# Eight extra staging slots for the first weight and activation fetches, laid over the transposed-probability buffer, with a reordered start and tail of the schedule

A Trainium2 kernel in raw Bass, reviewed for correctness before it was run.

## The reference

~~~python
import numpy as np
import jax
import jax.numpy as jnp
def _softmax(x, axis=-1):
    return jax.nn.softmax(x, axis=axis)
def _gelu(x):
    return jax.nn.gelu(x, approximate=True)
def _silu(x):
    return jax.nn.silu(x)
def _sigmoid(x):
    return jax.nn.sigmoid(x)
def _layernorm(x, axis=-1, eps=1e-05):
    m = jnp.mean(x, axis=axis, keepdims=True)
    v = jnp.var(x, axis=axis, keepdims=True)
    return (x - m) / jnp.sqrt(v + eps)
def _scatter_add(tgt, idx, src, axis=0):
    return tgt.at[idx].add(src)
def _segment_sum(src, seg, n):
    return jax.ops.segment_sum(src, seg, n)
kernel_name = 'mk_seq_postln_d1_jaxref_r8_14a54f'
def setup_inputs(seed: int=0):
    np.random.seed(seed)
    _w = jnp.asarray
    def _L0_attn_setup():
        import jax, jax.numpy as jnp
        import numpy as np
        HIDDEN = 512
        NUM_HEADS = 32
        NUM_KV_HEADS = 8
        HEAD_DIM = 128
        key = jax.random.key(seed)
        k0, k1, k2, k3, k4 = jax.random.split(key, 5)
        B, S = (1, 256)
        s = 0.02
        return {'hidden_states': jax.random.normal(k0, (B, S, HIDDEN), dtype=jnp.float32), 'Wq': jax.random.normal(k1, (HIDDEN, NUM_HEADS * HEAD_DIM), dtype=jnp.float32) * s, 'Wk': jax.random.normal(k2, (HIDDEN, NUM_KV_HEADS * HEAD_DIM), dtype=jnp.float32) * s, 'Wv': jax.random.normal(k3, (HIDDEN, NUM_KV_HEADS * HEAD_DIM), dtype=jnp.float32) * s, 'Wo': jax.random.normal(k4, (NUM_HEADS * HEAD_DIM, HIDDEN), dtype=jnp.float32) * s}
    _L0_attn_in = _L0_attn_setup()
    def _L0_ffn_setup():
        import jax, jax.numpy as jnp
        import numpy as np
        def sparsemax(z):
            E = z.shape[-1]
            z_sorted = -jnp.sort(-z, axis=-1)
            z_cum = jnp.cumsum(z_sorted, axis=-1)
            k = jnp.arange(1, E + 1, dtype=z.dtype)
            support = 1.0 + k * z_sorted > z_cum
            k_z = jnp.sum(support, axis=-1, keepdims=True)
            tau_sum = jnp.take_along_axis(z_cum, k_z.astype(jnp.int32) - 1, axis=-1)
            tau = (tau_sum - 1.0) / k_z.astype(z.dtype)
            return jnp.maximum(z - tau, 0.0)
        key = jax.random.key(seed)
        ks = jax.random.split(key, 6)
        B, S, D_IN, D_OUT, E, R = (8, 256, 512, 512, 8, 16)
        x = jax.random.normal(ks[0], (B, S, D_IN), dtype=jnp.float32)
        W_base = jax.random.normal(ks[1], (D_OUT, D_IN), dtype=jnp.float32) * D_IN ** (-0.5)
        b_base = jax.random.normal(ks[2], (D_OUT,), dtype=jnp.float32) * 0.01
        W_router = jax.random.normal(ks[3], (E, D_IN), dtype=jnp.float32) * D_IN ** (-0.5)
        b_router = jnp.zeros((E,), dtype=jnp.float32)
        lora_A = jax.random.normal(ks[4], (E, D_IN, R), dtype=jnp.float32) * D_IN ** (-0.5)
        lora_B = jnp.zeros((E, R, D_OUT), dtype=jnp.float32)
        return {'x': x, 'W_base': W_base, 'b_base': b_base, 'W_router': W_router, 'b_router': b_router, 'lora_A': lora_A, 'lora_B': lora_B}
    _L0_ffn_in = _L0_ffn_setup()
    _d = {'L0_attn_hidden_states': _L0_attn_in['hidden_states'], 'L0_attn_Wq': _L0_attn_in['Wq'], 'L0_attn_Wk': _L0_attn_in['Wk'], 'L0_attn_Wv': _L0_attn_in['Wv'], 'L0_attn_Wo': _L0_attn_in['Wo'], 'L0_ffn_W_base': _L0_ffn_in['W_base'], 'L0_ffn_b_base': _L0_ffn_in['b_base'], 'L0_ffn_W_router': _L0_ffn_in['W_router'], 'L0_ffn_b_router': _L0_ffn_in['b_router'], 'L0_ffn_lora_A': _L0_ffn_in['lora_A'], 'L0_ffn_lora_B': _L0_ffn_in['lora_B']}
    _x0 = _d['L0_attn_hidden_states']
    _d['L0_attn_hidden_states'] = jax.random.normal(jax.random.fold_in(jax.random.key(seed), 1), (2, 512, 512), dtype=_x0.dtype)
    del _x0
    return _d
def reference(L0_attn_hidden_states, L0_attn_Wq, L0_attn_Wk, L0_attn_Wv, L0_attn_Wo, L0_ffn_W_base, L0_ffn_b_base, L0_ffn_W_router, L0_ffn_b_router, L0_ffn_lora_A, L0_ffn_lora_B):
    def _L0_attn_ref(hidden_states, Wq, Wk, Wv, Wo):
        import jax, jax.numpy as jnp
        import numpy as np
        HIDDEN = 512
        NUM_HEADS = 32
        NUM_KV_HEADS = 8
        HEAD_DIM = 128
        B, S, _ = hidden_states.shape
        n_rep = NUM_HEADS // NUM_KV_HEADS
        q = (hidden_states @ Wq).reshape(B, S, NUM_HEADS, HEAD_DIM).transpose(0, 2, 1, 3)
        k = (hidden_states @ Wk).reshape(B, S, NUM_KV_HEADS, HEAD_DIM).transpose(0, 2, 1, 3)
        v = (hidden_states @ Wv).reshape(B, S, NUM_KV_HEADS, HEAD_DIM).transpose(0, 2, 1, 3)
        k = jnp.repeat(k, n_rep, axis=1)
        v = jnp.repeat(v, n_rep, axis=1)
        scale = HEAD_DIM ** (-0.5)
        scores = jnp.einsum('bhqd,bhkd->bhqk', q, k) * scale
        causal = jnp.tril(jnp.ones((S, S), dtype=bool))
        scores = jnp.where(causal[None, None], scores, jnp.float32(-jnp.inf))
        probs = jax.nn.softmax(scores, axis=-1)
        out = jnp.einsum('bhqk,bhkd->bhqd', probs, v)
        out = out.transpose(0, 2, 1, 3).reshape(B, S, NUM_HEADS * HEAD_DIM)
        return out @ Wo
    def _L0_ffn_ref(x, W_base, b_base, W_router, b_router, lora_A, lora_B):
        import jax, jax.numpy as jnp
        import numpy as np
        def sparsemax(z):
            E = z.shape[-1]
            z_sorted = -jnp.sort(-z, axis=-1)
            z_cum = jnp.cumsum(z_sorted, axis=-1)
            k = jnp.arange(1, E + 1, dtype=z.dtype)
            support = 1.0 + k * z_sorted > z_cum
            k_z = jnp.sum(support, axis=-1, keepdims=True)
            tau_sum = jnp.take_along_axis(z_cum, k_z.astype(jnp.int32) - 1, axis=-1)
            tau = (tau_sum - 1.0) / k_z.astype(z.dtype)
            return jnp.maximum(z - tau, 0.0)
        base_out = jnp.einsum('bsd,od->bso', x, W_base) + b_base
        logits = jnp.einsum('bsd,ed->bse', x, W_router) + b_router
        weights = sparsemax(logits)
        h = jnp.einsum('bsd,edr->bser', x, lora_A)
        expert_out = jnp.einsum('bser,bse,ero->bso', h, weights, lora_B)
        return base_out + expert_out
    x = L0_attn_hidden_states
    x = _layernorm(x + _L0_attn_ref(x, L0_attn_Wq, L0_attn_Wk, L0_attn_Wv, L0_attn_Wo), axis=-1)
    x = _layernorm(x + _L0_ffn_ref(x, L0_ffn_W_base, L0_ffn_b_base, L0_ffn_W_router, L0_ffn_b_router, L0_ffn_lora_A, L0_ffn_lora_B), axis=-1)
    return x
_drawn_inputs = setup_inputs
def setup_inputs(seed=0):
    import zlib
    import numpy as np
    out = dict(_drawn_inputs(seed))
    spreads = {'L0_ffn_b_router': (0.0, 0.525), 'L0_ffn_lora_B': (0.0, 0.1)}
    factors = {'L0_attn_Wq': 4.558, 'L0_attn_Wk': 4.49, 'L0_ffn_b_base': 8.0}
    for name, (base, spread) in spreads.items():
        noise = np.random.default_rng([zlib.crc32(name.encode()), seed]).standard_normal(out[name].shape)
        drawn = base * np.exp(spread * noise) if base else spread * noise
        out[name] = jnp.asarray(drawn.astype(out[name].dtype))
    for name, factor in factors.items():
        out[name] = (out[name] * factor).astype(out[name].dtype)
    return out
~~~

## The kernel before

This version passed the check below.

Parts that the change does not touch are left out, as marked.

~~~python
import numpy as np
import concourse.bass as bass
from concourse import mybir
from contextlib import ExitStack
G, B, NI, HG, C = 8, 2, 4, 4, 4
NU, NT = G * B, G * B * NI
SCALE = 128.0 ** -0.5
EPS = 1e-5
NRAW, NWO, NV = 4, 4, 16
TWO15 = 32768.0
BIG = 3.0e38
def v_tile(u, i):
    p, r = divmod(u, 4)
    if u == 0:
        return 0, 4 + i
    if i not in (1, 2):
        return None
    if r == 0:
        return p, 5 + i
    return (p + 1, 2 * r - 3 + i) if p < 3 else None
def v_slot(p, tt):
    return (8 * p + tt) % NV
def loads(u, i):
    g, b = divmod(u, B)
    out = []
    if b == 0 and g < G - 1:
        out += {1: [("wq", g + 1, 0), ("wk", g + 1)], 2: [("wq", g + 1, 1), ("wq", g + 1, 2)], 3: [("wq", g + 1, 3)]}.get(i, [])
    if u % 4 == 0 and i == 3 and u // 4 < 3:
        out += [("wv", u // 4 + 1, k) for k in range(2)]
    if u == NU - 2:
        out += {1: [("wb", 0), ("wb", 1)], 2: [("lb",), ("wra",)], 3: [("wb", 2), ("wb", 3)]}.get(i, [])
    return out
def projections(u, i):
    steps = {0: [("Q", u + 1, 1), ("Q", u + 1, 2)], 1: [("Q", u + 1, 3)], 2: [("Q", u + 2, 0)], 3: [("K", u + 2)]}[i]
    return [x for x in steps if x[1] < NU]
WORK = {"PV": 3, "W": 3, "Q": 12, "K": 12, "Vp": 6, "F": 3}
def shares(others, n):
    total = sum(WORK.get(x[0], 0) for x in others)
    runs, at = [[] for _ in range(n)], 0
    for x in others:
        w = WORK.get(x[0], 0)
        runs[min(n - 1, int(n * (at + w / 2) / total))].append(x)
        at += w
    return runs
def ahead(t, others):
    if t >= NT:
        yield from others
        return
    runs = shares(others, 6)
    if t % NI == 0:
        yield ("S0", t, 0)
        yield from runs[0]
        yield ("exp", t, 0)
        yield ("exp", t, 1)
        yield ("S0", t, 2)
        yield ("inv", t, 0)
        yield from runs[1]
        yield ("exp", t, 2)
        yield ("norm", t, 0)
        yield ("exp", t, 3)
        yield from runs[2]
        yield ("rest", t, 0)
        yield from runs[3]
    else:
        for h in range(HG):
            yield ("S", t, h)
            if h == 2:
                yield ("inv", t, 0)
            yield ("exp", t, h)
            if h == 2:
                yield ("norm", t, 0)
            yield from runs[h]
            if h == 3:
                yield ("rest", t, 0)
    yield ("inv", t, 1)
    yield ("norm", t, 1)
    yield from runs[4]
    yield ("rest", t, 1)
    yield from runs[5]
def plan():
    yield ("consts",)
    first = [("wk", 0)] + [("x", 0, c) for c in range(C)] + [("wq", 0, h) for h in range(HG)]
    first += [("wv", 0, k) for k in range(2)] + [("x", 1, c) for c in range(C)] + [("wo", 0, h) for h in range(HG)]
    for piece in first:
        yield ("fetch", *piece)
    yield ("rows",)
    yield from first[0:6]
    yield ("warm",)
    yield ("K", 0)
    yield ("wq", 0, 1)
    yield ("wq", 0, 2)
    yield ("Q", 0, 0)
    yield ("wq", 0, 3)
    yield ("xmax", 0)
    yield ("Q", 0, 1)
    yield ("wv", 0, 0)
    yield ("wv", 0, 1)
    yield ("x", 1, 0)
    yield ("Q", 0, 2)
    yield ("wmax", 0)
    yield ("S0", 0, 0)
    yield ("x", 1, 1)
    yield ("exp", 0, 0)
    yield ("exp", 0, 1)
    yield ("x", 1, 2)
    yield ("x", 1, 3)
    yield ("Q", 0, 3)
    yield ("xmax", 1)
    yield ("inv", 0, 0)
    yield ("norm", 0, 0)
    yield ("vt", 0)
    yield ("Q", 1, 0)
    yield ("rest", 0, 0)
    yield ("S0", 0, 2)
    yield ("exp", 0, 2)
    yield ("exp", 0, 3)
    yield ("vb", 0)
    yield ("Vp", 0, 0)
    yield ("inv", 0, 1)
    yield ("norm", 0, 1)
    yield ("Vp", 0, 1)
    yield ("rest", 0, 1)
    yield ("wo", 0, 0)
    yield from ahead(1, [("Vp", 0, 2), ("wo", 0, 1), ("K", 1), ("wo", 0, 2), ("Vp", 0, 3), ("wo", 0, 3)])
    for t in range(NT):
        u, i = divmod(t, NI)
        g, b = divmod(u, B)
        late = u == NU - 1
        fill = [("W", t - 1, h) for h in range(HG)] if t else []
        if b == 0 and i == 0 and g:
            fill += [("wo", g, h) for h in range(HG)]
            for h in range(HG):
                yield ("fetch", "wo", g, h)
        fill[0 if i == 1 else len(fill):0 if i == 1 else len(fill)] = projections(u, i)
        if u % 4 == 1 and i == 0 and u // 4 < 3:
            fill[4:4] = [("vt", u // 4 + 1)]
            fill += [("vb", u // 4 + 1)]
        if v_tile(u, i):
            fill += [("Vp", *v_tile(u, i))]
        if u == NU - 2 and i == 3:
            fill = [("st1", 0), ("st1", 1)] + fill + [("ln1", 0), ("zt", 0)]
        pv = [("PV", t, j) for j in range(i + 1)]
        for piece in loads(u, i):
            yield ("fetch", *piece)
        if not late:
            yield from ahead(t + 2, pv + fill)
        elif i < 3:
            if i:
                fill.insert(2, ("F", i - 1))
            yield from ahead(t + 2, pv[0:1] + [("ln1", i + 1)] + fill[0:2] + pv[1:] + fill[2:4] + [("st1", i + 2)] + fill[4:])
            yield ("R", i)
            yield ("sp", i)
            yield ("base", i, 0, C)
            yield ("zt", i + 1)
            if i:
                yield ("fin", i - 1)
            yield ("ht", i)
        else:
            yield ("ln1", i + 1)
            yield from fill[0:2]
            yield ("F", i - 1)
            yield ("PV", t, 0)
            yield ("R", i)
            yield ("sp", i)
            yield ("PV", t, 1)
            yield fill[2]
            yield ("st1", i + 2)
            yield ("PV", t, 2)
            yield fill[3]
            yield ("PV", t, 3)
            yield ("base", i, 0, C)
            yield ("zt", i + 1)
            yield ("fin", i - 1)
            yield ("ht", i)
        yield from loads(u, i)
        if u % 4 == 0 and i == 3 and u // 4 < 3:
            yield ("wmax", u // 4 + 1)
    yield ("ln1", 5)
    yield ("st1", 6)
    for h in range(HG):
        yield ("W", NT - 1, h)
    yield ("ln1", 6)
    yield ("st1", 7)
    yield ("R", 4)
    yield ("zt", 5)
    yield ("sp", 4)
    yield ("F", 3)
    yield ("ln1", 7)
    yield ("base", 4, 0, C)
    yield ("zt", 6)
    yield ("R", 5)
    yield ("ht", 4)
    yield ("sp", 5)
    yield ("base", 5, 0, C)
    yield ("zt", 7)
    yield ("fin", 3)
    yield ("F", 4)
    yield ("R", 6)
    yield ("ht", 5)
    yield ("sp", 6)
# ... lines 201 to 206 left out
    yield ("base", 7, 0, 3)
    yield ("ht", 7)
    yield ("F", 6)
    yield ("base", 7, 3, C)
    yield ("st2", 5)
    yield ("fin", 5)
    yield ("st2", 6)
    yield ("fin", 6)
    yield ("F", 7)
    yield ("st2", 7)
    yield ("fin", 7)
PIECES = ("wk", "x", "wq", "wv", "wo", "wra", "wb", "lb")
def on_dve(name, key):
    if name == "wk":
        return key == (0,)
    if name == "x":
        return key[0] == 0 or key[1] % 2 == 1
    if name == "wq":
        return key[0] == 0 and key[1] % 2 == 0
    if name == "wv":
        return key == (0, 1)
    return name == "wo" and key[0] == 0 and key[1] % 2 == 0
class Seen:
    def __init__(self, engine):
        self.engine, self.most = engine, {}
    def wait_ge(self, sem, n):
        if self.most.get(sem.name, 0) < n:
            self.engine.wait_ge(sem, n)
            self.most[sem.name] = n
def post_ln_block(nc, xT_d, x_d, wq_d, wk_d, wv_d, wo_d, wb_d, wra_d, lb_d, bb_d, br_d, out_d):
    f32, f32r, f16, i32 = mybir.dt.float32, mybir.dt.float32r, mybir.dt.float16, mybir.dt.int32
    ALU, ACT = mybir.AluOpType, mybir.ActivationFunctionType
    ctx = ExitStack()
    with ctx:
        def sb(name, shape, dt=f32):
            return ctx.enter_context(nc.sbuf_tensor(name, shape, dt))
        raw = sb("raw", [128, NRAW * 512 + 32])
        xT = [sb("xT_hi", [128, C, 1024], f32r), sb("xT_lo", [128, C, 1024], f32r)]
        wq = [sb("wq_hi", [128, HG, 512], f32r), sb("wq_lo", [128, HG, 512], f32r)]
        wk = [sb("wk_hi", [128, 512], f32r), sb("wk_lo", [128, 512], f32r)]
        wv = [sb("wv_hi", [128, 1024], f32r), sb("wv_lo", [128, 1024], f32r)]
# ... lines 248 to 268 left out
        bb = sb("bb", [128, 512])
        br = sb("br", [128, 8])
        ik = sb("ik", [128, 8])
        ones8 = sb("ones8", [128, 8])
        mhalf = sb("mhalf", [128, 1])
        st = sb("st", [128, 8, 6])
        mv = sb("mv", [128, 8, 2])
        vs = sb("vs", [128, 8])
        rstd = sb("rstd", [128, 8])
        nmr = sb("nmr", [128, 4])
        hwT = [sb("hwT_hi", [128, 2, 128], f32r), sb("hwT_lo", [128, 2, 128], f32r)]
        bank = [ctx.enter_context(nc.psum_tensor(f"bank{n}", [128, 512], f32)) for n in range(8)]
        zT = wq
        wb = [[x[:, c * 512:(c + 1) * 512] for x in wv] for c in range(2)]
        wb += [[x[:, s, :] for x in wq] for s in (2, 3)]
        sp = raw[:, 0:128].rearrange("p (q n) -> p q n", q=2)
        hw = raw[:, 512:768].rearrange("p (q n) -> p q n", q=2)
        rl = raw[:, 768:1040].rearrange("p (q n) -> p q n", q=2)
        wras = qTs[:, 0, :, 0:2, :].rearrange("p s a n -> p s (a n)")[:, :, 0:544]
        wra = [wras[:, 0, :], wras[:, 1, :]]
        lb = [x[:, :] for x in wk]
        order = list(plan())
        signals = {
            "K": ["K", "kT_hi", "kT_lo"], "Q": ["Q", "qT_hi", "qT_lo"], "Vp": ["Vp", "v_hi", "v_lo"],
            "xmax": ["xmax"], "wmax": ["wmax"], "vt": ["vt", "allmax", "bound", "power", "factor"], "vb": ["vb", "vsc"], "exp": ["exp"], "rows": ["rows", "biases"],
            "st1": ["st1_bn", "st1_mv", "st1_var", "st1"], "ln1": ["ln1"], "zt": ["zt", "zT_hi", "zT_lo", "zb"],
            "R": ["R"], "base": ["base"],
            "sp": ["ra_half", "ra", "sp0", "sp1", "sp2", "sp3", "sp4", "hw"],
            "ht": ["ht", "hwT_hi", "hwT_lo"],
            "consts": ["mask0", "ident0", "mask", "ident", "mhalf", "ones8", "ones1", "ik"],
        }
        number, sems, unit = {}, {}, {}
        def count(kind, *key, by=1):
            if kind not in sems:
                sems[kind], number[kind], unit[kind] = ctx.enter_context(nc.semaphore(f"s_{kind}")), {}, by
            number[kind][key] = len(number[kind]) + 1
        def done(kind, *key):
            return sems[kind], number[kind][key] * unit[kind]
        pieces = {}
        for name, *key in order:
            if name == "fetch":
                n = pieces[tuple(key)] = len(pieces)
                count(f"raw{n % NRAW}", n, by=16)
            elif name in PIECES:
                count("hi", name, *key)
                count("lo_dve" if on_dve(name, tuple(key)) else "lo_pool", name, *key)
            elif name in ("S", "S0"):
                for m in range(1 + (name == "S0")):
                    count("S", key[0], key[1] + m)
                    count("max", key[0], key[1] + m)
                if name == "S0":
                    count("masked", *key)
            elif name == "inv":
                count("ri0", *key)
                count("ri", *key)
            elif name == "norm":
                for h in range(2):
                    count("p_hi", key[0], 2 * key[1] + h)
            elif name == "rest":
                count("p_lo", *key)
                count(f"turned{key[1]}", key[0], by=16)
# ... lines 330 to 356 left out
            else:
                for kind in signals.get(name, ()):
                    count(kind, *key)
        def piece_done(name, *key):
            return done("lo_dve" if on_dve(name, key) else "lo_pool", name, *key)
        free = {"S": [(n, None) for n in (0, 1, 2)], "A": [(n, None) for n in (3, 4, 5, 6, 7)]}
        place, freed = {}, {}
        def take(kind, *step):
            place[step], freed[step] = free[kind].pop(0)
        def give(kind, step, *event):
            free[kind].append((place[step], event))
        for step in order:
# ... lines 369 to 404 left out
            elif name == "ht":
                take("S", *step)
                give("S", step, "hwT_lo", *key)
        def source(name, key):
            if name == "x":
                return xT_d.rearrange("(c p) t -> p c t", p=128)[:, key[1], key[0] * 512:(key[0] + 1) * 512]
# ... lines 411 to 421 left out
                return wra_d.rearrange("(c p) n -> p c n", p=128)
            if name == "wb":
                return wb_d.rearrange("(c p) n -> p c n", p=128)[:, key[0], :]
            return lb_d
        def halves(name, key):
            if name == "x":
                return [t[:, key[1], key[0] * 512:(key[0] + 1) * 512] for t in xT]
            if name == "wk":
                return [t[:, :] for t in wk]
            if name == "wq":
                return [t[:, key[1], :] for t in wq]
            if name == "wv":
                return [t[:, key[1] * 512:(key[1] + 1) * 512] for t in wv]
            if name == "wo":
                return [t[:, (HG * key[0] + key[1]) % NWO, :] for t in wo]
            return wra if name == "wra" else wb[key[0]] if name == "wb" else lb
        def raw_of(name, key, blocks=False):
            cols = 544 if name == "wra" else 512
            at = 512 * (3 if name == "wra" else pieces[(name, *key)] % NRAW)
            r = raw[:, at:at + cols]
            parts = {"wk": C, "wq": C, "wv": 2, "wra": C}.get(name)
            return r.rearrange("p (c n) -> p c n", c=parts) if parts and blocks else r
        def halves_of_probs(t, h):
            w = 128 * (t % NI + 1)
            both = p16[:, h // 2, 0:4 * w].rearrange("p (s h n) -> p s h n", s=2, h=2)
            return both[:, 0, h % 2, :], both[:, 1, h % 2, :]
        def turned_of(t, j, s):
            w = 128 * (t % NI + 1)
            two = 2 * (t % 2)
            x = pT16[:, two:two + 2, 0:4 * w].rearrange("p a (s h n) -> p a s h n", s=2, h=2)
            return x[:, :, s, :, j * 128:(j + 1) * 128]
        def unscale(t):
            p, r = divmod(t // NI, 4)
            return vsc[:, p, 2 + r % 2:3 + r % 2]
        def psum(*step):
            return bank[place[step]]
        block = ctx.enter_context(nc.Block())
        @block.sync
        def _(eng):
            sp_ = Seen(eng)
            for name, *key in order:
                key = tuple(key)
                if name == "fetch":
                    n = pieces[key]
                    if n >= NRAW:
                        sp_.wait_ge(*piece_done(*list(pieces)[n - NRAW]))
                    eng.dma_start(raw_of(key[0], key[1:], True), source(key[0], key[1:])).then_inc(sems[f"raw{n % NRAW}"], 16)
                elif name == "rows":
                    eng.dma_start(bb[:, :], bb_d.rearrange("(a n) -> a n", a=1).to_broadcast([128, 512])).then_inc(sems["bb"], 16)
                    eng.dma_start(br[:, :], br_d.rearrange("(a n) -> a n", a=1).to_broadcast([128, 8])).then_inc(sems["br"], 16)
                    eng.dma_start(y[:, :, :], x_d.rearrange("(k p) n -> p k n", p=128)).then_inc(sems["rows"], 16)
                elif name == "rest":
                    t, q = key
                    cols = 512 * (t % NI + 1)
                    sp_.wait_ge(*done("p_lo", t, q))
                    if t >= 2:
                        sp_.wait_ge(*done("PV", t - 2))
                    eng.dma_start_transpose(
                        pT16[:, 2 * (t % 2) + q, 0:cols].rearrange("p (c n) -> p c n", n=128),
                        p16[:, q, 0:cols]).then_inc(sems[f"turned{q}"], 16)
                elif name == "fin":
                    k, = key
                    sp_.wait_ge(*done("ln2_dve" if k == 7 else "ln2_act", k))
                    eng.dma_start(out_d[k * 128:(k + 1) * 128, :], y[:, k, :]).then_inc(sems["out"], 16)
            eng.wait_ge(sems["out"], 16 * 8)
        @block.gpsimd
        def _(eng):
            pool = Seen(eng)
            for name, *key in order:
                key = tuple(key)
                if name == "consts":
                    eng.memset(mask[:, :], 0.0).then_inc(sems["mask0"], 1)
                    eng.memset(ident[:, :], 0.0).then_inc(sems["ident0"], 1)
                    pool.wait_ge(*done("mask0"))
                    eng.affine_select(out=mask[:, 384:512], in_=mask[:, 384:512], compare_op=ALU.is_ge, fill=-BIG,
                                      base=0, pattern=[[-1, 128]], channel_multiplier=1).then_inc(sems["mask"], 1)
                    pool.wait_ge(*done("ident0"))
                    eng.affine_select(out=ident[:, :], in_=ident[:, :], compare_op=ALU.not_equal, fill=1.0,
                                      base=0, pattern=[[-1, 128]], channel_multiplier=1).then_inc(sems["ident"], 1)
                    eng.memset(mhalf[:, :], -0.5).then_inc(sems["mhalf"], 1)
                    eng.memset(ones8[:, :], 1.0).then_inc(sems["ones8"], 1)
# ... lines 503 to 511 left out
                elif name == "st1":
# ... lines 513 to 518 left out
                    eng.tensor_tensor(out=rstd[:, n:n + 1], in0=vs[:, n:n + 1], in1=mhalf[:, :],
                                      op=ALU.pow).then_inc(sems["st1"], 1)
                elif name == "zt":
                    k, = key
                    pool.wait_ge(*done("bb"))
                    pool.wait_ge(*done("zt", k))
                    eng.tensor_tensor(out=y[:, k, :], in0=y[:, k, :], in1=bb[:, :], op=ALU.add).then_inc(sems["zb"], 1)
                elif name == "st2" or name == "F" and key[0] < 5:
                    k, = key
                    n = k % 4
                    pool.wait_ge(*done("st2_mv", k))
                    eng.tensor_scalar(vs[:, 4 + n:5 + n], mv[:, 4 + n, 1:2], EPS, None, ALU.add).then_inc(sems["st2_var"], 1)
                    pool.wait_ge(*done("st2_var", k))
                    eng.tensor_tensor(out=rstd[:, 4 + n:5 + n], in0=vs[:, 4 + n:5 + n], in1=mhalf[:, :],
                                      op=ALU.pow).then_inc(sems["st2"], 1)
                    if k < 7:
                        pool.wait_ge(*done("st2", k))
                        eng.tensor_scalar(nmr[:, n:n + 1], mv[:, 4 + n, 0:1], -1.0, rstd[:, 4 + n:5 + n], ALU.mult,
                                          ALU.mult).then_inc(sems["nmr"], 1)
        @block.scalar
        def _(eng):
            act = Seen(eng)
            for name, *key in order:
                key = tuple(key)
                if name in PIECES:
                    n = pieces[(name, *key)]
                    hi, lo = halves(name, key)
                    act.wait_ge(*done(f"raw{n % NRAW}", n))
                    if name == "wk" and key[0]:
                        act.wait_ge(*done("K", 2 * key[0] - 1))
                    elif name == "wq" and key[0]:
                        act.wait_ge(*done("Q", 2 * key[0] - 1, key[1]))
                    elif name == "wo" and key[0]:
                        act.wait_ge(*done("W", 8 * key[0] - 1))
                    elif name == "wv" and key[0]:
                        act.wait_ge(*done("Vp", key[0] - 1, 7))
                    elif name == "wra":
                        act.wait_ge(*done("S", 4 * NU - 5, HG - 1))
                    elif name == "wb":
                        act.wait_ge(*(done("Vp", 3, 7) if key[0] < 2 else done("Q", NU - 1, key[0])))
                    elif name == "lb":
                        act.wait_ge(*done("K", NU - 1))
                    eng.activation(hi, raw_of(name, key), ACT.Copy).then_inc(sems["hi"], 1)
                elif name == "K":
                    u, = key
                    act.wait_ge(*done("K", u))
                    if u >= 2:
                        act.wait_ge(*done("S", 4 * u - 5, HG - 1))
                    eng.activation(kTs[:, u % 2, 0, :], psum("K", u)[:, :], ACT.Copy).then_inc(sems["kT_hi"], 1)
                elif name == "Q":
                    u, h = key
                    act.wait_ge(*done("Q", u, h))
                    if u >= 2:
                        act.wait_ge(*done("S", 4 * u - 5, h))
                    eng.activation(qTs[:, u % 2, 0, h, :], psum("Q", u, h)[:, :], ACT.Copy).then_inc(sems["qT_hi"], 1)
                elif name == "Vp":
                    p, tt = key
                    act.wait_ge(*done("Vp", p, tt))
                    old = 8 * p + tt - NV
                    if old >= 0:
                        act.wait_ge(*done("PV", 4 * (2 * (2 * (old // 8) + 1) + old % 8 // 4) + 3))
                    act.wait_ge(*done("vsc", p))
                    eng.activation(v16[:, 0, v_slot(p, tt), :], psum("Vp", p, tt)[:, 0:256], ACT.Copy,
                                   scale=vsc[:, p, tt // 4:tt // 4 + 1]).then_inc(sems["v_hi"], 1)
                elif name == "exp":
                    t, h = key
                    w = 128 * (t % NI + 1)
                    k = 4 * (t % 2) + h
                    act.wait_ge(*done("max", t, h))
                    eng.activation(pr[:, h, 0:w], pr[:, h, 0:w], ACT.Exp, bias=mx[:, k:k + 1], scale=-1.0,
                                   accum_out=rs[:, k:k + 1]).then_inc(sems["exp"], 1)
                elif name == "norm":
                    t, q = key
                    w = 128 * (t % NI + 1)
                    act.wait_ge(*done("ri", t, q))
                    if t:
                        act.wait_ge(*done(f"turned{q}", t - 1))
                    for h in (2 * q, 2 * q + 1):
                        k = 4 * (t % 2) + h
                        eng.activation(halves_of_probs(t, h)[0], pr[:, h, 0:w], ACT.Copy,
                                       scale=ri[:, 1, k:k + 1]).then_inc(sems["p_hi"], 1)
                elif name == "PV" and key[1] == key[0] % NI:
                    t = key[0]
                    act.wait_ge(*done("PV", t))
                    if t >= 2:
                        act.wait_ge(*done("W", t - 2))
                    eng.activation(oT[0][:, t % 2, :], psum("PV", t)[:, :], ACT.Copy, scale=unscale(t)).then_inc(sems["oT_hi"], 1)
                elif name == "zt":
                    k, = key
                    act.wait_ge(*done("zt", k))
                    if k >= 2:
                        act.wait_ge(*done("base", k - 2))
                        act.wait_ge(*done("R", k - 2))
                    else:
                        act.wait_ge(*done("Q", NU - 1, 1))
                    eng.activation(zT[0][:, k % 2, :], psum("zt", k)[:, :], ACT.Copy).then_inc(sems["zT_hi"], 1)
                elif name == "sp":
                    k, = key
                    for piece in list(pieces)[-NRAW:]:
                        act.wait_ge(*piece_done(*piece))
                    act.wait_ge(*done("R", k))
                    eng.activation(rl[:, k % 2, :], psum("R", k)[:, 136:272], ACT.Copy).then_inc(sems["ra_half"], 1)
                elif name == "ht":
                    k, = key
                    act.wait_ge(*done("ht", k))
                    if k >= 2:
                        act.wait_ge(*done("F", k - 2))
                    eng.activation(hwT[0][:, k % 2, :], psum("ht", k)[:, 0:128], ACT.Copy).then_inc(sems["hwT_hi"], 1)
                elif name == "fin" and key[0] < 7:
                    k, = key
                    n = k % 4
                    act.wait_ge(*done("nmr", k))
                    eng.activation(y[:, k, :], y[:, k, :], ACT.Identity, bias=nmr[:, n:n + 1],
                                   scale=rstd[:, 4 + n:5 + n]).then_inc(sems["ln2_act"], 1)
        @block.vector
        def _(eng):
            dve = Seen(eng)
            for name, *key in order:
# ... lines 637 to 660 left out
                elif name == "xmax":
# ... lines 662 to 664 left out
                    eng.tensor_reduce(out=rowmax[:, b:b + 1], in_=xT[0][:, :, b * 512:(b + 1) * 512].bitcast(f32),
                                      axis=mybir.AxisListType.XY, op=ALU.max, apply_absolute_value=True).then_inc(sems["xmax"], 1)
                elif name == "wmax":
                    p, = key
                    for k in range(2):
                        dve.wait_ge(*done("hi", "wv", p, k))
                    if p:
                        dve.wait_ge(*done("vt", p - 1))
                    eng.tensor_reduce(out=rowmax[:, 2:3], in_=wv[0][:, :].bitcast(f32),
                                      axis=mybir.AxisListType.X, op=ALU.max, apply_absolute_value=True).then_inc(sems["wmax"], 1)
                elif name == "vt":
                    p, = key
                    m = 2 if p else 0
                    dve.wait_ge(*done("vt", p))
                    eng.tensor_reduce(
                        out=allmax[:, m:3], in_=psum("vt", p)[0:1, 128 * m:384].rearrange("p (a n) -> p a n", n=128),
# ... lines 681 to 688 left out
                    if p:
                        dve.wait_ge(*done("vb", p - 1))
                    eng.tensor_scalar(factor[:, 2:4], power[:, :], 2.0 ** -20, None, ALU.mult)
                    eng.tensor_scalar(factor[:, 0:2].bitcast(i32), power[:, :].bitcast(i32), -1.0, float(259 << 23), ALU.mult,
                                      ALU.add).then_inc(sems["factor"], 1)
                elif name == "vb":
                    p, = key
                    dve.wait_ge(*done("vb", p))
                    eng.tensor_copy(vsc[:, p, :], psum("vt", p)[:, 384:388]).then_inc(sems["vsc"], 1)
                elif name == "S":
                    t, h = key
# ... lines 700 to 725 left out
                elif name == "inv":
                    t, q = key
                    k = 4 * (t % 2) + 2 * q
                    dve.wait_ge(*done("exp", t, 2 * q + 1))
                    eng.reciprocal(ri[:, 0, k:k + 2], rs[:, k:k + 2]).then_inc(sems["ri0"], 1)
                    dve.wait_ge(*done("ri0", t, q))
# ... lines 732 to 749 left out
                elif name == "W" and key[1] == HG - 1:
# ... lines 751 to 753 left out
                    k = 4 * b + i
                    dve.wait_ge(*(done("y", t - 8) if g else done("rows")))
                    dve.wait_ge(*done("W", t))
                    eng.tensor_tensor(out=y[:, k, :], in0=psum("W", t)[:, :], in1=y[:, k, :], op=ALU.add).then_inc(sems["y"], 1)
# ... lines 758 to 764 left out
                elif name == "ln1":
                    k, = key
                    n = k % 4
                    dve.wait_ge(*done("st1", k))
                    eng.tensor_scalar(y[:, k, :], y[:, k, :], mv[:, n, 0:1], rstd[:, n:n + 1], ALU.subtract,
                                      ALU.mult).then_inc(sems["ln1"], 1)
                elif name == "zt":
                    k, = key
# ... lines 773 to 825 left out
        @block.tensor
        def _(eng):
            pe = Seen(eng)
            half3 = ((0, 0), (0, 1), (1, 0))
            for name, *key in order:
# ... lines 831 to 839 left out
                elif name == "K":
# ... lines 841 to 843 left out
                    xs = [[t[:, c, b * 512:(b + 1) * 512] for t in xT] for c in range(C)]
                    pe.wait_ge(*piece_done("wk", g))
                    for c in range(C):
                        pe.wait_ge(*done("hi", "x", b, c))
                        for w in range(2):
                            eng.matmul(out, wk[w][:, c * 128:(c + 1) * 128], xs[c][0], start=c == 0 and w == 0, stop=False)
                    for c in range(C):
                        pe.wait_ge(*piece_done("x", b, c))
                        made = eng.matmul(out, wk[0][:, c * 128:(c + 1) * 128], xs[c][1], start=False, stop=c == C - 1)
                    made.then_inc(sems["K"], 1)
                elif name == "Q":
                    u, h = key
                    g, b = divmod(u, B)
                    out = psum("Q", u, h)[:, :]
                    pe.wait_ge(*piece_done("wq", g, h))
                    for c in range(C):
                        pe.wait_ge(*piece_done("x", b, c))
                        for w, x in half3:
                            made = eng.matmul(out, wq[w][:, h, c * 128:(c + 1) * 128], xT[x][:, c, b * 512:(b + 1) * 512],
                                              start=c == 0 and w + x == 0, stop=c == C - 1 and w == 1)
                    made.then_inc(sems["Q"], 1)
                elif name == "Vp":
                    p, tt = key
                    out = psum("Vp", p, tt)[:, 0:256]
                    for k in range(2):
                        pe.wait_ge(*piece_done("wv", p, k))
                    for c in range(C):
                        pe.wait_ge(*piece_done("x", tt // 4, c))
                        for x, w in half3:
                            made = eng.matmul(out, xT[x][:, c, tt * 128:(tt + 1) * 128], wv[w][:, c * 256:(c + 1) * 256],
                                              start=c == 0 and w + x == 0, stop=c == C - 1 and x == 1)
                    made.then_inc(sems["Vp"], 1)
                elif name == "S":
                    t, h = key
# ... lines 878 to 895 left out
                elif name == "PV":
# ... lines 897 to 908 left out
                    if j == i:
                        made.then_inc(sems["PV"], 1)
                elif name == "W":
                    t, h = key
                    g = t // NI // B
                    s = (HG * g + h) % NWO
                    pe.wait_ge(*piece_done("wo", g, h))
                    pe.wait_ge(*done("oT_lo", t))
                    for a, w in half3:
# ... lines 918 to 921 left out
                elif name == "vt":
                    p, = key
                    m = 2 if p else 0
                    pe.wait_ge(*done("wmax", p))
                    for k in range(m, 3):
                        if k < 2:
                            pe.wait_ge(*done("xmax", k))
                        made = eng.transpose(psum("vt", p)[0:1, 128 * k:128 * (k + 1)], rowmax[:, k:k + 1], ident[:, :])
                    made.then_inc(sems["vt"], 1)
                elif name == "vb":
                    p, = key
                    pe.wait_ge(*done("ones1"))
                    pe.wait_ge(*done("factor", p))
                    eng.matmul(psum("vt", p)[:, 384:388], ones1[:, :], factor[:, :], start=True, stop=True).then_inc(sems["vb"], 1)
                elif name == "zt":
                    k, = key
                    out = psum("zt", k)
                    pe.wait_ge(*done("ln1", k))
                    for c in range(C):
                        made = eng.transpose(out[:, c * 128:(c + 1) * 128], y[:, k, c * 128:(c + 1) * 128], ident[:, :])
                    made.then_inc(sems["zt"], 1)
                elif name == "base":
                    k, c0, c1 = key
                    pe.wait_ge(*done("zT_lo", k))
                    for c in range(c0, c1):
                        pe.wait_ge(*piece_done("wb", c))
                        for z, w in half3:
                            made = eng.matmul(psum("base", k)[:, :], zT[z][:, k % 2, c * 128:(c + 1) * 128], wb[c][w],
                                              start=c == 0 and z + w == 0, stop=False)
                    if c1 == C:
                        made.then_inc(sems["base"], 1)
                elif name == "R":
                    k, = key
                    out = psum("R", k)[:, 0:272].rearrange("p (a n) -> p a n", a=2)
                    pe.wait_ge(*piece_done("wra"))
                    pe.wait_ge(*done("zT_lo", k))
                    for c in range(C):
# ... lines 959 to 973 left out
def kernel(L0_attn_hidden_states, L0_attn_Wq, L0_attn_Wk, L0_attn_Wv, L0_attn_Wo, L0_ffn_W_base, L0_ffn_b_base,
# ... lines 975 to 989 left out
    args = [nc.dram_tensor(f"in_{n}", a.shape, mybir.dt.from_np(a.dtype), kind="ExternalInput").ap()
            for n, a in arrays.items()]
    args.append(nc.dram_tensor("out", (1024, 512), mybir.dt.float32, kind="ExternalOutput").ap())
# ... lines 993 to 996 left out
~~~

## The change

The change lets the first twelve input pieces be fetched without waiting for conversions. Pieces 4 to 11 land in eight extra 512-column slots carved out of `pT16`, which holds no transposed probabilities yet. Later pieces go back to rotating over the four `raw` slots. The opening schedule takes `x` of the second batch and `K`/`Q` of the next unit earlier. The last attention unit gets hand-placed runs so that router, base and layer-norm work fills its gaps.

~~~diff
--- before.py
+++ after.py
@@ -5,9 +5,9 @@
 G, B, NI, HG, C = 8, 2, 4, 4, 4
 NU, NT = G * B, G * B * NI
 SCALE = 128.0 ** -0.5
 EPS = 1e-5
-NRAW, NWO, NV = 4, 4, 16
+NRAW, NEXTRA, NWO, NV = 4, 8, 4, 16
 TWO15 = 32768.0
 BIG = 3.0e38
 def v_tile(u, i):
     p, r = divmod(u, 4)
@@ -30,9 +30,9 @@
     if u == NU - 2:
         out += {1: [("wb", 0), ("wb", 1)], 2: [("lb",), ("wra",)], 3: [("wb", 2), ("wb", 3)]}.get(i, [])
     return out
 def projections(u, i):
-    steps = {0: [("Q", u + 1, 1), ("Q", u + 1, 2)], 1: [("Q", u + 1, 3)], 2: [("Q", u + 2, 0)], 3: [("K", u + 2)]}[i]
+    steps = {0: [("Q", u + 1, 1), ("Q", u + 1, 2)][u == 0:], 1: [("Q", u + 1, 3)], 2: [("Q", u + 2, 0)], 3: [("K", u + 2)]}[i]
     return [x for x in steps if x[1] < NU]
 WORK = {"PV": 3, "W": 3, "Q": 12, "K": 12, "Vp": 6, "F": 3}
 def shares(others, n):
     total = sum(WORK.get(x[0], 0) for x in others)
@@ -41,13 +41,9 @@
         w = WORK.get(x[0], 0)
         runs[min(n - 1, int(n * (at + w / 2) / total))].append(x)
         at += w
     return runs
-def ahead(t, others):
-    if t >= NT:
-        yield from others
-        return
-    runs = shares(others, 6)
+def ahead(t, runs):
     if t % NI == 0:
         yield ("S0", t, 0)
         yield from runs[0]
         yield ("exp", t, 0)
@@ -79,9 +75,9 @@
     yield from runs[5]
 def plan():
     yield ("consts",)
     first = [("wk", 0)] + [("x", 0, c) for c in range(C)] + [("wq", 0, h) for h in range(HG)]
-    first += [("wv", 0, k) for k in range(2)] + [("x", 1, c) for c in range(C)] + [("wo", 0, h) for h in range(HG)]
+    first += [("x", 1, c) for c in range(C)] + [("wv", 0, k) for k in range(2)] + [("wo", 0, h) for h in range(HG)]
     for piece in first:
         yield ("fetch", *piece)
     yield ("rows",)
     yield from first[0:6]
@@ -92,37 +88,39 @@
     yield ("Q", 0, 0)
     yield ("wq", 0, 3)
     yield ("xmax", 0)
     yield ("Q", 0, 1)
+    yield ("x", 1, 0)
+    yield ("x", 1, 1)
+    yield ("Q", 0, 2)
+    yield ("x", 1, 2)
+    yield ("S0", 0, 0)
+    yield ("x", 1, 3)
+    yield ("exp", 0, 0)
+    yield ("exp", 0, 1)
+    yield ("Q", 0, 3)
+    yield ("inv", 0, 0)
+    yield ("norm", 0, 0)
     yield ("wv", 0, 0)
     yield ("wv", 0, 1)
-    yield ("x", 1, 0)
-    yield ("Q", 0, 2)
-    yield ("wmax", 0)
-    yield ("S0", 0, 0)
-    yield ("x", 1, 1)
-    yield ("exp", 0, 0)
-    yield ("exp", 0, 1)
-    yield ("x", 1, 2)
-    yield ("x", 1, 3)
-    yield ("Q", 0, 3)
-    yield ("xmax", 1)
-    yield ("inv", 0, 0)
-    yield ("norm", 0, 0)
-    yield ("vt", 0)
     yield ("Q", 1, 0)
     yield ("rest", 0, 0)
     yield ("S0", 0, 2)
+    yield ("xmax", 1)
+    yield ("wmax", 0)
     yield ("exp", 0, 2)
     yield ("exp", 0, 3)
-    yield ("vb", 0)
-    yield ("Vp", 0, 0)
+    yield ("K", 1)
+    yield ("vt", 0)
     yield ("inv", 0, 1)
     yield ("norm", 0, 1)
-    yield ("Vp", 0, 1)
+    yield ("Q", 1, 1)
+    yield ("vb", 0)
     yield ("rest", 0, 1)
+    yield ("Vp", 0, 0)
     yield ("wo", 0, 0)
-    yield from ahead(1, [("Vp", 0, 2), ("wo", 0, 1), ("K", 1), ("wo", 0, 2), ("Vp", 0, 3), ("wo", 0, 3)])
+    yield ("wo", 0, 1)
+    yield from ahead(1, shares([("Vp", 0, 1), ("wo", 0, 2), ("Vp", 0, 2), ("wo", 0, 3), ("Vp", 0, 3)], 6))
     for t in range(NT):
         u, i = divmod(t, NI)
         g, b = divmod(u, B)
         late = u == NU - 1
@@ -134,52 +132,59 @@
         fill[0 if i == 1 else len(fill):0 if i == 1 else len(fill)] = projections(u, i)
         if u % 4 == 1 and i == 0 and u // 4 < 3:
             fill[4:4] = [("vt", u // 4 + 1)]
             fill += [("vb", u // 4 + 1)]
+        if i == 1:
+            fill[len(fill) - 2:len(fill) - 2] = loads(u, i)
         if v_tile(u, i):
             fill += [("Vp", *v_tile(u, i))]
-        if u == NU - 2 and i == 3:
-            fill = [("st1", 0), ("st1", 1)] + fill + [("ln1", 0), ("zt", 0)]
         pv = [("PV", t, j) for j in range(i + 1)]
         for piece in loads(u, i):
             yield ("fetch", *piece)
-        if not late:
-            yield from ahead(t + 2, pv + fill)
-        elif i < 3:
-            if i:
-                fill.insert(2, ("F", i - 1))
-            yield from ahead(t + 2, pv[0:1] + [("ln1", i + 1)] + fill[0:2] + pv[1:] + fill[2:4] + [("st1", i + 2)] + fill[4:])
-            yield ("R", i)
-            yield ("sp", i)
-            yield ("base", i, 0, C)
-            yield ("zt", i + 1)
-            if i:
-                yield ("fin", i - 1)
-            yield ("ht", i)
+        if u == NU - 2 and i == 3:
+            yield from ahead(t + 2, shares([("st1", 0), ("st1", 1)] + fill + pv[0:2] + [("ln1", 0)] + pv[2:] + [("zt", 0)], 6))
+        elif not late:
+            yield from ahead(t + 2, shares(pv + fill, 6))
+        elif i == 0:
+            yield from ahead(t + 2, [fill[0:2] + [("ln1", 1)], pv, fill[2:4], [("R", 0), ("st1", 2)], [("base", 0, 0, C)],
+                                     [("sp", 0), ("zt", 1)]])
+        elif i == 1:
+            yield from ahead(t + 2, [fill[0:2] + [("ln1", 2)], pv, fill[2:4], [("ht", 0), ("R", 1), ("st1", 3)],
+                                     [("F", 0), ("base", 1, 0, C)], [("sp", 1), ("zt", 2)]])
+        elif i == 2:
+            yield from fill
+            yield ("ln1", 3)
+            yield from pv
+            yield ("R", 2)
+            yield ("ht", 1)
+            yield ("st1", 4)
+            yield ("sp", 2)
+            yield ("F", 1)
+            yield ("base", 2, 0, C)
+            yield ("zt", 3)
+            yield ("fin", 0)
         else:
-            yield ("ln1", i + 1)
-            yield from fill[0:2]
-            yield ("F", i - 1)
-            yield ("PV", t, 0)
-            yield ("R", i)
-            yield ("sp", i)
-            yield ("PV", t, 1)
-            yield fill[2]
-            yield ("st1", i + 2)
-            yield ("PV", t, 2)
-            yield fill[3]
-            yield ("PV", t, 3)
-            yield ("base", i, 0, C)
-            yield ("zt", i + 1)
-            yield ("fin", i - 1)
-            yield ("ht", i)
-        yield from loads(u, i)
+            yield from fill
+            yield ("ln1", 4)
+            yield ("R", 3)
+            yield ("ht", 2)
+            yield ("st1", 5)
+            yield ("sp", 3)
+            yield ("F", 2)
+            yield from pv
+            yield ("base", 3, 0, C)
+            yield ("zt", 4)
+            yield ("fin", 1)
+            yield ("ht", 3)
+        if i != 1:
+            yield from loads(u, i)
         if u % 4 == 0 and i == 3 and u // 4 < 3:
             yield ("wmax", u // 4 + 1)
     yield ("ln1", 5)
     yield ("st1", 6)
     for h in range(HG):
         yield ("W", NT - 1, h)
+    yield ("fin", 2)
     yield ("ln1", 6)
     yield ("st1", 7)
     yield ("R", 4)
     yield ("zt", 5)
@@ -221,12 +226,14 @@
         return key == (0,)
     if name == "x":
         return key[0] == 0 or key[1] % 2 == 1
     if name == "wq":
-        return key[0] == 0 and key[1] % 2 == 0
+        return key == (0, 0)
     if name == "wv":
         return key == (0, 1)
     return name == "wo" and key[0] == 0 and key[1] % 2 == 0
+def slot(n):
+    return n if n < NRAW + NEXTRA else n % NRAW
 class Seen:
     def __init__(self, engine):
         self.engine, self.most = engine, {}
     def wait_ge(self, sem, n):
@@ -283,8 +290,9 @@
         wb += [[x[:, s, :] for x in wq] for s in (2, 3)]
         sp = raw[:, 0:128].rearrange("p (q n) -> p q n", q=2)
         hw = raw[:, 512:768].rearrange("p (q n) -> p q n", q=2)
         rl = raw[:, 768:1040].rearrange("p (q n) -> p q n", q=2)
+        extra = pT16[:, :, :].rearrange("p a (b n) -> p (a b) n", b=2).bitcast(f32)
         wras = qTs[:, 0, :, 0:2, :].rearrange("p s a n -> p s (a n)")[:, :, 0:544]
         wra = [wras[:, 0, :], wras[:, 1, :]]
         lb = [x[:, :] for x in wk]
         order = list(plan())
@@ -307,9 +315,9 @@
         pieces = {}
         for name, *key in order:
             if name == "fetch":
                 n = pieces[tuple(key)] = len(pieces)
-                count(f"raw{n % NRAW}", n, by=16)
+                count(f"raw{slot(n)}", n, by=16)
             elif name in PIECES:
                 count("hi", name, *key)
                 count("lo_dve" if on_dve(name, tuple(key)) else "lo_pool", name, *key)
             elif name in ("S", "S0"):
@@ -436,10 +444,10 @@
                 return [t[:, (HG * key[0] + key[1]) % NWO, :] for t in wo]
             return wra if name == "wra" else wb[key[0]] if name == "wb" else lb
         def raw_of(name, key, blocks=False):
             cols = 544 if name == "wra" else 512
-            at = 512 * (3 if name == "wra" else pieces[(name, *key)] % NRAW)
-            r = raw[:, at:at + cols]
+            at = slot(pieces[(name, *key)])
+            r = raw[:, 512 * at:512 * at + cols] if at < NRAW else extra[:, at - NRAW, :]
             parts = {"wk": C, "wq": C, "wv": 2, "wra": C}.get(name)
             return r.rearrange("p (c n) -> p c n", c=parts) if parts and blocks else r
         def halves_of_probs(t, h):
             w = 128 * (t % NI + 1)
@@ -462,10 +470,10 @@
             for name, *key in order:
                 key = tuple(key)
                 if name == "fetch":
                     n = pieces[key]
-                    if n >= NRAW:
-                        sp_.wait_ge(*piece_done(*list(pieces)[n - NRAW]))
+                    if n >= NRAW + NEXTRA:
+                        sp_.wait_ge(*piece_done(*list(pieces)[n - NRAW if n >= 2 * NRAW + NEXTRA else n - NRAW - NEXTRA]))
                     eng.dma_start(raw_of(key[0], key[1:], True), source(key[0], key[1:])).then_inc(sems[f"raw{n % NRAW}"], 16)
                 elif name == "rows":
                     eng.dma_start(bb[:, :], bb_d.rearrange("(a n) -> a n", a=1).to_broadcast([128, 512])).then_inc(sems["bb"], 16)
                     eng.dma_start(br[:, :], br_d.rearrange("(a n) -> a n", a=1).to_broadcast([128, 8])).then_inc(sems["br"], 16)
@@ -475,8 +483,11 @@
                     cols = 512 * (t % NI + 1)
                     sp_.wait_ge(*done("p_lo", t, q))
                     if t >= 2:
                         sp_.wait_ge(*done("PV", t - 2))
+                    else:
+                        for piece in list(pieces)[NRAW:NRAW + NEXTRA]:
+                            sp_.wait_ge(*piece_done(*piece))
                     eng.dma_start_transpose(
                         pT16[:, 2 * (t % 2) + q, 0:cols].rearrange("p (c n) -> p c n", n=128),
                         p16[:, q, 0:cols]).then_inc(sems[f"turned{q}"], 16)
                 elif name == "fin":
@@ -542,9 +553,9 @@
                 key = tuple(key)
                 if name in PIECES:
                     n = pieces[(name, *key)]
                     hi, lo = halves(name, key)
-                    act.wait_ge(*done(f"raw{n % NRAW}", n))
+                    act.wait_ge(*done(f"raw{slot(n)}", n))
                     if name == "wk" and key[0]:
                         act.wait_ge(*done("K", 2 * key[0] - 1))
                     elif name == "wq" and key[0]:
                         act.wait_ge(*done("Q", 2 * key[0] - 1, key[1]))
~~~

## The check

The check is the build for the chip, then a run in the instruction-level simulator with its race detector on. The run must end, and the outputs must be finite and agree with the reference within bounds. The ways it can end:

A. it passes
B. a data race: two accesses to the same memory (SBUF, PSUM or DRAM) that nothing orders, a PSUM bank conflict among them
C. a semaphore race: a wait that different increments can meet, or an increment or clear that is not ordered with a wait and can change what the wait sees
D. deadlock or hang: instructions wait on each other for ever, whether the build finds the cycle, the simulator stops, or the run times out
E. NaN or inf turns up in an output or on the way
F. wrong values: finite, but they differ from the reference by more than the check allows
G. a read of memory that was never written or still holds another tile's data, or an access out of bounds
H. the build refuses the kernel: no space, an operand or instruction that the hardware rules do not allow, or a check of the builder such as low-precision accumulation
I. the chip stops the program with an error

## The review, before the run

**Staging semaphores (least trust).**
- Three places must name the same semaphore for a piece: its count, its wait and its increment.
- The count is now `count(f"raw{slot(n)}", n, by=16)`. ScalarE waits with `act.wait_ge(*done(f"raw{slot(n)}", n))`.
- The fetch still ends in `.then_inc(sems[f"raw{n % NRAW}"], 16)`.
- `slot(n)` equals `n` for n < 12, so the names disagree for n = 4..11.

With numbers:
- The order is wk0 = 0, x(0,0..3) = 1..4, wq(0,0..3) = 5..8, x(1,0..3) = 9..12, wv = 13..14, wo = 15..18.
- `raw0` receives 16 from each of pieces 0, 4 and 8. `raw1` receives it from 1, 5 and 9, and `raw2` and `raw3` follow the same pattern.
- `raw4`..`raw11` are allocated and never incremented.

Two consequences follow.

1. ScalarE's first staging wait, for wk0, is `raw0 >= 16`. The sync queue issues fetches 0, 4 and 8 with no wait between them, because the guard now starts at `n >= NRAW + NEXTRA`. Three DMAs in flight feed one semaphore, and increments of 4 or 8 can satisfy the wait meant for 0. The Trainium skill's DMA page says completion is not FIFO and asks for one semaphore per in-flight slot. Before the change, fetch n waited for `piece_done` of n − 4, so two fetches on one semaphore never overlapped.

2. ScalarE later reaches x(0,3), piece 4, and waits for `raw4 >= 16`. Nothing raises `raw4`. ScalarE stops, K(0) never gets its last operand, and everything stalls.

The mixed increments come first in time, at the first staging wait. The stall shows only once the other engines have run dry. A detector that reports as it runs names the semaphore race. One that reports only at the end would let the hang come first.

**Memory reuse of `pT16`.** Eight slots of 512 fp32 take 16 KiB per partition, which fits four rows of 2048 fp16. For t < 2, `rest` waits for `piece_done` of pieces 4..11 before a transpose writes there. For t >= 2 it waits for `PV(t-2)`. The buffer is safe if the staging waits worked.

**Reuse of `raw`.** Fetches 12..15 wait for pieces 0..3 (`n - NRAW - NEXTRA`), and from 16 on they wait for n − 4. Those are the correct predecessors in each slot.

**`wra`, 544 columns wide.** The old code fixed it at slot 3; the new code uses `slot(...)`. There are 19 first pieces, 28 wo, 35 wq/wk and 6 wv, which makes 88. Then come wb0, wb1 and lb, so `wra` is piece 91, and 91 % 4 = 3. It still ends at column 2080, the width of `raw`.

**View and shapes.** `extra` bitcasts fp16 to fp32 over contiguous 1024-element runs. Only 512-column x and wq pieces land there. A refusal of the bitcast is possible but unlikely.

**Plan edits.**
- `[u == 0:]` slices by a bool and drops only Q(1,1), which the opening now yields. K(1) also moved to the opening.
- `ahead` no longer handles t >= NT. The late branch calls it only for i = 0 and 1, so t + 2 stays below 32.
- For i == 1 the loads are inserted into `fill` and skipped at the end of the trip, so they occur once.
- `fin` 0, 1 and 2 each occur once, and the visible tail continues from `fin` 3.

**`on_dve`.** wq(0,2) moves its low-half count from `lo_dve` to `lo_pool`. Counting and waiting both use this function.

**Sync order.** Fetches 16..18 wait for x(1,3) and the two wv conversions. None of those depends on `rest`, so no cycle appears there.

**PSUM.** Places and release events are still derived from `order`, so reordering recomputes them. Some of that code is not shown.

**Numerics.** The arithmetic is unchanged.

Chances: A 1%, B 3%, C 54%, D 38%, E 1%, F 1%, G 1%, H 1%, I 0%.

Forecast: C

## The result

The version failed with a semaphore race.

~~~text
SemaphoreRace: Activation (I-854) waits for semaphore $108 s_raw0 >= 16, which can be met by SP (I-52) (incremented it to 16) and also by SP (I-56) (incremented it to 32): on hardware the wait may pass after either.
~~~

## The repair

A later version passed the same check. Against the failing version:

~~~diff
--- before.py
+++ after.py
@@ -467,19 +467,19 @@
         @block.sync
         def _(eng):
             sp_ = Seen(eng)
             for name, *key in order:
                 key = tuple(key)
                 if name == "fetch":
                     n = pieces[key]
                     if n >= NRAW + NEXTRA:
                         sp_.wait_ge(*piece_done(*list(pieces)[n - NRAW if n >= 2 * NRAW + NEXTRA else n - NRAW - NEXTRA]))
-                    eng.dma_start(raw_of(key[0], key[1:], True), source(key[0], key[1:])).then_inc(sems[f"raw{n % NRAW}"], 16)
+                    eng.dma_start(raw_of(key[0], key[1:], True), source(key[0], key[1:])).then_inc(sems[f"raw{slot(n)}"], 16)
                 elif name == "rows":
                     eng.dma_start(bb[:, :], bb_d.rearrange("(a n) -> a n", a=1).to_broadcast([128, 512])).then_inc(sems["bb"], 16)
                     eng.dma_start(br[:, :], br_d.rearrange("(a n) -> a n", a=1).to_broadcast([128, 8])).then_inc(sems["br"], 16)
                     eng.dma_start(y[:, :, :], x_d.rearrange("(k p) n -> p k n", p=128)).then_inc(sems["rows"], 16)
                 elif name == "rest":
                     t, q = key
                     cols = 512 * (t % NI + 1)
                     sp_.wait_ge(*done("p_lo", t, q))
                     if t >= 2:
~~~

## Why

The fault is a semaphore name that was changed in two of three places. The counting pass became `count(f"raw{slot(n)}", n, by=16)`. ScalarE's wait became `act.wait_ge(*done(f"raw{slot(n)}", n))`. The fetch on the sync queue kept `.then_inc(sems[f"raw{n % NRAW}"], 16)`.

`slot(n)` returns `n` while n is below `NRAW + NEXTRA` = 12, and `n % NRAW` after that. The names therefore agree for pieces 0..3 and from 12 onward, and disagree for 4..11. Piece 0 is `("wk", 0)`, pieces 1..4 are the four blocks of `x` for batch 0, and piece 8 is `("wq", 0, 3)`. As the code stood, fetches 0, 4 and 8 all raised `s_raw0`, while `s_raw4` to `s_raw11` existed with no incrementer.

The second half is the relaxed guard. Before the change, fetch n waited for `piece_done` of piece n − 4. Two fetches on one semaphore were thus never in flight together. Now `if n >= NRAW + NEXTRA:` lets fetches 0..11 issue with no wait.

The message follows:

- The counting pass puts piece 0 first on `raw0`, so ScalarE's wait for it is `s_raw0 >= 16`.
- The sync queue adds 16 for piece 0 and 16 more for piece 4, with nothing of ScalarE's between them.
- The tool reports SP (I-52) raising the semaphore to 16 and SP (I-56) raising it to 32. Their spacing of four fits fetches 0 and 4, issued one instruction apiece.
- The wait at Activation (I-854) could therefore be met by a fetch into `extra` while the bytes of `wk` were still arriving in `raw`.

A second consequence lay behind it, not reached in the run shown. In code order ScalarE converts pieces 0..3 and then comes to piece 4, where it would wait for `raw4 >= 16`. No instruction raises `s_raw4`, so that wait could not be met. The race was reported first.

The repair changes one line, to `.then_inc(sems[f"raw{slot(n)}"], 16)`. Each of pieces 0..11 then raises its own semaphore, so `s_raw0` gets 16 from piece 0 alone. Its next increment comes from piece 12, whose fetch waits for `piece_done` of 12 − 12 = 0. Fetches 13..15 likewise wait for pieces 1..3, and from 16 on each fetch waits for the piece four before. `s_raw4` to `s_raw11` each reach 16 once.

This is a cure: every staging wait on a `raw` semaphore now has a single incrementer that can meet it, and the wait for piece 4 gains its producer. The repaired version passed the same check. The repair touches nothing else, so the schedule edits, the `pT16` overlay, its guard in `rest` and the changed `on_dve` needed no edit for the check to pass.

The evidence does not settle whether the simulator's data would have been wrong at that wait. It also does not show what the run would have reported had the race not stopped it.

## On a chip

Yes. The DMA skill page says two DMAs in flight that share one semaphore can fill each other's count, so ScalarE could convert `wk` bytes that had not landed. By the code, `s_raw4` is never raised, so ScalarE would then wait for ever at piece 4; neither outcome was run on a chip.

## The review in hindsight

The review was right on the letter and the cause. The deciding step was to set count, wait and increment side by side and see that only the fetch still used `n % NRAW`. It then numbered the pieces and found 0, 4 and 8 on `raw0`. The dropped guard completed the argument: "the guard now starts at `n >= NRAW + NEXTRA`", so those fetches overlap.

It also found the hang at `raw4` and chose between the two by which would be met first, with 54 against 38. The result agrees with that order: the report names `s_raw0 >= 16`, the first staging wait, which comes before any wait on `raw4`. One number in the remaining checks is wrong: `NT` is 8 × 2 × 4 = 64, and the late calls of `ahead` get t + 2 = 62 and 63, which are below 64, not below 32. The conclusion drawn there still holds.

## What to carry to other kernels

When the mapping from an item to its semaphore changes, list every place that names it: the count, each wait and each increment. Evaluate the mapping in all of them for the first indices where old and new differ. When a change also lets more DMAs fly at once, check that no two of them raise one semaphore with a wait on it that either of them can meet. A wait on a value that either of two unordered increments can reach proves nothing about which data has landed.
